# A change to a kernel

A Trainium2 kernel in raw Bass for eight cores. Each change is traced through the code before it is run; then its result is given, and at the end why.

## The inputs

From the reference program:

~~~python
kernel_name = 'mk_recurrent_d1_jaxref_2048_9d3a5e'
def setup_inputs(seed: int = 0):
    np.random.seed(seed)
    _w = jnp.asarray
    def _L0_attn_setup():
        import jax, jax.numpy as jnp
        import numpy as np
        D_HEAD = 64
        WINDOW = 64
        ROPE_BASE = 10000.0
        def _rope(x):
            L, d = (x.shape[-2], x.shape[-1])
            half = d // 2
            inv_freq = 1.0 / ROPE_BASE ** (jnp.arange(half, dtype=jnp.float32) / half)
            ang = jnp.arange(L, dtype=jnp.float32)[:, None] * inv_freq
            cos, sin = (jnp.cos(ang), jnp.sin(ang))
            x1, x2 = (x[..., :half], x[..., half:])
            return jnp.concatenate([x1 * cos - x2 * sin, x1 * sin + x2 * cos], axis=-1)
        key = jax.random.key(seed)
        ks = jax.random.split(key, 4)
        B, L, D, H = (4, 2048, 2048, 2048)
        nh = H // D_HEAD
        S = 16
        u = jax.random.normal(ks[0], (B, L, D), jnp.float32)
        Wqkv = jax.random.normal(ks[1], (3 * H, D), jnp.float32) / np.sqrt(D)
        bqkv = jnp.zeros((3 * H,), jnp.float32)
        Wo = jax.random.normal(ks[2], (D, H), jnp.float32) / np.sqrt(H)
        bo = jnp.zeros((D,), jnp.float32)
        sinks = jax.random.normal(ks[3], (nh, S, D_HEAD), jnp.float32) / np.sqrt(D_HEAD)
        return {'u': u, 'Wqkv': Wqkv, 'bqkv': bqkv, 'Wo': Wo, 'bo': bo, 'sinks': sinks}
    _L0_attn_in = _L0_attn_setup()
    def _L0_ffn_setup():
        import jax, jax.numpy as jnp
        import numpy as np
        HIDDEN = 2048
        INTER = 8192
        BATCH, LOCAL_SEQ = (2, 4096)
        key = jax.random.key(seed)
        k1, k2, k3 = jax.random.split(key, 3)
        h_shard = jax.random.normal(k1, (BATCH, LOCAL_SEQ, HIDDEN), dtype=jnp.float32)
        w_gate_up = jax.random.normal(k2, (2 * INTER, HIDDEN), dtype=jnp.float32) * 0.02
        w_down = jax.random.normal(k3, (HIDDEN, INTER), dtype=jnp.float32) * 0.02
        return {'h_shard': h_shard, 'w_gate_up': w_gate_up, 'w_down': w_down}
    _L0_ffn_in = _L0_ffn_setup()
    _d = {
        "L0_attn_u": _L0_attn_in["u"],
        "L0_attn_Wqkv": _L0_attn_in["Wqkv"],
        "L0_attn_bqkv": _L0_attn_in["bqkv"],
        "L0_attn_Wo": _L0_attn_in["Wo"],
        "L0_attn_bo": _L0_attn_in["bo"],
        "L0_attn_sinks": _L0_attn_in["sinks"],
        "L0_ffn_w_gate_up": _L0_ffn_in["w_gate_up"],
        "L0_ffn_w_down": _L0_ffn_in["w_down"],
    }
    _x0 = _d["L0_attn_u"]
    _d["L0_attn_u"] = jax.random.normal(jax.random.fold_in(jax.random.key(seed), 1), (2, 4096, 2048), dtype=_x0.dtype)
    del _x0
    return _d
~~~

## The kernel

This version passes the check below. Parts that the changes do not touch are left out, as marked.

~~~python
import numpy as np
from contextlib import ExitStack
import concourse.bass as bass
import concourse.mybir as mybir
from concourse.bass_utils import run_bass_kernel_spmd
F32 = mybir.dt.float32
BF16 = mybir.dt.bfloat16
AF = mybir.ActivationFunctionType
OP = mybir.AluOpType
B, L, D = 2, 4096, 2048
NCORE = 8
TOK = 1024
HALO = 64
EXT = TOK + 2 * HALO
NT = EXT // 128
DH, NH, NS = 64, 32, 16
NG = 8
NCH = 64
NEG = -1.0e30
BIG = 3.0e38
SW = 272
NSLOT_RING = 6
LO_CH = 26
CHUNKS = [1, 3, 3, 3, 3, 3, 3, 3, 4, 38]
NPT = 128
LAG = 4
def chunk_base(st):
    return sum(CHUNKS[:st])
def stage_units(st):
    out = []
    ch = list(range(chunk_base(st), chunk_base(st + 1)))
    def chunk():
        if ch:
            c = ch.pop(0)
            out.extend([("g", c, 0), ("g", c, 1), ("u", c, 0), ("u", c, 1)])
    if st == 0:
        for tt in range(NT):
            out.extend([("v", 0, tt), ("v", 1, tt)])
    if st < NG:
        out.extend([("q", st, i) for i in range(4)])
        chunk()
        out.extend([("k", st, i) for i in range(6)])
        chunk()
        if st >= 2:
            out.extend([("v", st, tt) for tt in range(NT)])
    while ch:
        chunk()
    return out
WEIGHT = {"q": 8, "k": 6, "v": 4, "g": 8, "u": 8}
NST = len(CHUNKS)
def steps_of(st):
    if st < 1 or st > NG:
        return 0, 0
    return 16 * (st - 1), 16 * st + (LAG if st == NG else 0)
def steps_after(st, k):
    lo, hi = steps_of(st)
    us = stage_units(st)
    tot = sum(WEIGHT[u[0]] for u in us)
    before = sum(WEIGHT[u[0]] for u in us[:k])
    upto = before + WEIGHT[us[k][0]]
    return range(lo + before * (hi - lo) // tot, lo + upto * (hi - lo) // tot)
def unit_table():
    idx = {}
    for st in range(NST):
        for u in stage_units(st):
            idx[u] = len(idx)
    return idx
UNIT = unit_table()
NU = len(UNIT)
def slot_list():
    slots, end = [], []
    for st in range(NST):
        for kind, x, i in stage_units(st):
            if kind == "v" and i == 0:
                for part in range(2):
                    slots.append(("v", x, part))
                    end.append(UNIT[("v", x, NT - 1)] + 1)
            elif kind == "q" and i % 2 == 0:
                slots.append(("q", x, i // 2))
                end.append(UNIT[("q", x, i + 1)] + 1)
            elif kind == "k" and i % 3 == 0:
                slots.append(("k", x, i // 3))
                end.append(UNIT[("k", x, i + 2)] + 1)
            elif kind in ("g", "u") and i == 0:
                slots.append((kind, x, 0))
                end.append(UNIT[(kind, x, 1)] + 1)
# ... lines 87 to 93 left out
SLOTS, SLOT_END = slot_list()
SLOT = {s: i for i, s in enumerate(SLOTS)}
NSLOT = len(SLOTS)
Q_RANGE = [(0, 512), (512, 512)]
K_RANGE = [(0, 384), (384, 384), (768, 384)]
def build_program():
    nc = bass.Bass("TRN2", target_bir_lowering=False)
    def din(name, shape):
        return nc.dram_tensor(name, shape, F32, kind="ExternalInput").ap()
# ... lines 103 to 109 left out
    d_snk_n = din("sinks_n", [32, 16 * 128])
    d_cos = din("cos_t", [128, EXT])
    d_sin = din("sin_t", [128, EXT])
    d_msk = din("masks", [128, 3 * 288])
    d_id = din("ident", [128, 128])
    d_out = nc.dram_tensor("out_t", [16, 128, TOK], F32, kind="ExternalOutput").ap()
    d_o = nc.dram_tensor("o_scr", [16, 128, TOK], BF16, kind="Internal").ap()
    base = (nc.sbuf_base + 63) // 64 * 64
    top = [base]
    def sb(name, shape, dt, at=None):
        per = int(np.prod(shape[1:])) * (4 if dt == F32 else 2)
        off = top[0] if at is None else at[0]
        t = nc.alloc_sbuf_tensor_at(name, shape, dt, offset=off)
        (top if at is None else at)[0] = off + (per + 31) // 32 * 32
        return t
# ... lines 125 to 138 left out
    hg_at = top[0]
# ... lines 140 to 147 left out
    def hid(c):
        return h_lo[:, c, :] if c < LO_CH else h_hi[:, c - LO_CH, :]
    at = [lo_at]
# ... lines 151 to 153 left out
    at = [hi_at]
    q_pad = [sb(f"q_pad{i}", [128, 2, 2, TOK], BF16, at) for i in range(2)]
    k_c = [sb(f"k_c{i}", [128, 2, EXT], BF16, at) for i in range(2)]
    v_p = [sb(f"v_p{i}", [128, NT, 2, 192], BF16, at) for i in range(2)]
    x1s = sb("x1s", [128, EXT], F32, at)
# ... lines 159 to 161 left out
    xr = [sb(f"xr{i}", [128, 2, 512], BF16, at) for i in range(2)]
    cos_t = sb("cos_sb", [128, EXT], F32, at)
    sin_t = sb("sin_sb", [128, EXT], F32, at)
    sm = [sb(f"sm{i}", [128, 2 * SW], F32, at) for i in range(2)]
    p_bf = [sb(f"p{i}", [128, 2 * SW], BF16, at) for i in range(3)]
    pt_sb = [sb(f"pt{i}", [128, 640], BF16, at) for i in range(2)]
    o_buf = [sb(f"o_buf{i}", [128, TOK], BF16, at) for i in range(2)]
    vb = [sb(f"vb{i}", [128, 256], F32, at) for i in range(2)]
    snk_n = sb("snk_n", [128, 16 * 128], BF16, at)
    snk_t = sb("snk_t", [128, 16 * NS], BF16, at)
    msk = sb("msk", [128, 3 * 288], F32, at)
    att_end = at[0]
    assert att_end <= nc.sbuf_usable_end, (att_end, nc.sbuf_usable_end)
    at = [xn_at]
# ... lines 176 to 178 left out
    at = [hg_at]
    ob = [sb(f"ob{i + 2}", [128, 512], F32, at) for i in range(2)] + ob_x
    at = [rest_at]
    ut = [sb(f"ut{i}", [128, 512], F32, at) for i in range(4)]
    assert at[0] <= nc.sbuf_usable_end
    with ExitStack() as es:
        eg = es.enter_context
        def ps(name, shape, dt):
            return eg(nc.psum_tensor(name, shape, dt))
        bank = [ps(f"bank{i}", [128, 512], F32) for i in range(4)]
        with ExitStack() as ln:
            ps_tr = [ln.enter_context(nc.psum_tensor(f"ps_tr{i}", [128, 8, 128], BF16))
                     for i in range(4)]
        ps_a = ps("ps_a", [128, 512], F32)
        ps_b = ps("ps_b", [128, 512], F32)
        ps_t = ps("ps_t", [128, 1024], BF16)
        ps_o = ps("ps_o", [128, 512], F32)
        def sem(name):
            return eg(nc.semaphore(name))
# ... lines 198 to 208 left out
        s_free = [sem(f"s_free{i}") for i in range(4)]
        s_tab = sem("s_tab")
        s_vb = [sem(f"s_vb{i}") for i in range(2)]
        s_snk = sem("s_snk")
        s_z = sem("s_z")
        s_rope = sem("s_rope")
        s_rel = [sem(f"s_rel{i}") for i in range(2)]
        s_tg = sem("s_tg")
        s_sc = sem("s_sc")
        s_mx = sem("s_mx")
        s_ex = sem("s_ex")
        s_nm = sem("s_nm")
        s_tp = sem("s_tp")
        s_pt = sem("s_pt")
        s_av = sem("s_av")
        s_oe = sem("s_oe")
        s_os = [sem(f"s_os{i}") for i in range(2)]
# ... lines 226 to 232 left out
        def n_ranges(r, p):
            return (r + 2 - p) // 2
        @block.sync
        def _(s):
# ... lines 237 to 239 left out
            s.dma_start(out=vb[0][:], in_=d_vb[0:1, :].broadcast_to([128, 256])).then_inc(s_vb[0], 16)
            s.dma_start(out=vb[1][:], in_=d_vb[1:2, :].broadcast_to([128, 256])).then_inc(s_vb[1], 16)
            for tt in range(4, NT):
                s.wait_ge(s_xn, tt - 3)
                s.dma_start(out=u_tok[tt % 4][:],
                            in_=d_u[tt * 128:(tt + 1) * 128, :]).then_inc(s_u[tt % 4], 16)
            s.dma_start(out=b_qk[:], in_=d_bqk).then_inc(s_tab, 16)
            s.dma_start(out=cos_t[:], in_=d_cos).then_inc(s_tab, 16)
            s.dma_start(out=sin_t[:], in_=d_sin).then_inc(s_tab, 16)
            s.dma_start(out=msk[:], in_=d_msk).then_inc(s_tab, 16)
            s.dma_start(out=bo_pc[:], in_=d_bo).then_inc(s_tab, 16)
            s.wait_ge(s_z, 5)
            for g in range(NG):
                if g >= 2:
                    s.wait_ge(s_sc, 16 * (g - 1))
                for i in range(5):
                    r = 5 * g + i
                    s.wait_ge(s_rope, r + 1)
                    off, ln = Q_RANGE[i] if i < 2 else K_RANGE[i - 2]
                    for x in range(2):
                        for h in range(4):
                            row = 64 * (h % 2) + 32 * x
                            if i < 2:
                                dst = q_pad[g % 2][row:row + 32, h // 2, h % 2, off:off + ln]
                            else:
                                dst = k_c[g % 2][row:row + 32, h // 2, off:off + ln]
                            s.dma_start(out=dst, in_=xr[r % 2][32 * h:32 * h + 32, x, 0:ln]
                                        ).then_inc(s_rel[r % 2], 16)
                if g >= 1 and g + 1 < NG:
                    gn = g + 1
                    n = UNIT[("v", gn - 2, NT - 1)]
                    s.wait_ge(s_free[n % 4], n // 4 + 1)
                    s.dma_start(out=vb[gn % 2][:], in_=d_vb[gn:gn + 1, :].broadcast_to([128, 256])
                                ).then_inc(s_vb[gn % 2], 16)
# ... lines 274 to 292 left out
        def _(g):
# ... lines 294 to 296 left out
            g.memset(v_p[0][:], 0.0).then_inc(s_z, 1)
            g.memset(v_p[1][:], 0.0).then_inc(s_z, 1)
            g.memset(q_pad[0][:], 0.0).then_inc(s_z, 1)
            g.memset(q_pad[1][:], 0.0).then_inc(s_z, 1)
            g.memset(snk_n[:], 0.0).then_inc(s_z, 1)
            g.wait_ge(s_z, 5)
            g.dma_start(out=snk_n[0:32, :], in_=d_snk_n).then_inc(s_snk, 16)
            g.dma_start(out=snk_t[:], in_=d_snk_t).then_inc(s_snk, 16)
            for i in range(NSLOT_RING, NSLOT):
                g.wait_ge(s_mm, SLOT_END[i - NSLOT_RING])
# ... lines 307 to 309 left out
        def _(t):
            t.wait_ge(s_id, 16)
            def weights(kind, x, part):
                i = SLOT[(kind, x, part)]
                t.wait_ge(s_w[i % NSLOT_RING], 16 * (i // NSLOT_RING + 1))
                return ring[i % NSLOT_RING]
            def held(kind, x, part):
                return ring[SLOT[(kind, x, part)] % NSLOT_RING]
            def bank_of(n):
                if n >= 4:
                    t.wait_ge(s_free[n % 4], n // 4)
                return bank[n % 4]
            def values(x, tt):
                wa, wb = (weights if tt == 0 else held)("v", x, 0), (weights if tt == 0 else held)("v", x, 1)
                p = bank_of(UNIT[("v", x, tt)])
                for kc in range(16):
                    w = wa if kc < 8 else wb
                    ins = t.matmul(p[:, 0:256], xn[:, kc, tt * 128:(tt + 1) * 128],
                                   w[:, (kc % 8) * 256:(kc % 8 + 1) * 256],
                                   start=(kc == 0), stop=(kc == 15))
                ins.then_inc(s_mm, 1)
            def project(w, p, lo, ln):
                for kc in range(16):
                    ins = t.matmul(p[:, 0:ln], w[:, kc * 128:(kc + 1) * 128],
                                   xn[:, kc, lo:lo + ln], start=(kc == 0), stop=(kc == 15))
                ins.then_inc(s_mm, 1)
            def scores(j):
                g, pp, qt = j // 16, j // 8 % 2, j % 8
                c = j // 8
                if j % 16 == 0:
                    for p in range(2):
                        t.wait_ge(s_rel[p], 128 * n_ranges(5 * g + 4, p))
                if j >= 1:
                    t.wait_ge(s_mx, j)
                q = [q_pad[g % 2][:, pp, hh, qt * 128:(qt + 1) * 128] for hh in range(2)]
                keys = k_c[g % 2][:, pp, qt * 128:qt * 128 + 256]
                snk = snk_t[:, c * NS:(c + 1) * NS]
                t.matmul(ps_a[:, 0:256], q[0], keys, start=True, stop=True)
                t.matmul(ps_a[:, 256:272], q[0], snk, start=True, stop=True)
                t.matmul(ps_b[:, 16:272], q[1], keys, start=True, stop=True)
                t.matmul(ps_b[:, 0:16], q[1], snk, start=True, stop=True).then_inc(s_sc, 1)
            def transposes(j):
                t.wait_ge(s_nm, j + 1)
                if j >= 1:
                    t.wait_ge(s_pt, j)
                p = p_bf[j % 3]
                for n, col in enumerate((0, 128, 256, 288, 416)):
                    ins = t.transpose(ps_t[:, n * 128:(n + 1) * 128], p[:, col:col + 128], id_bf[:])
                ins.then_inc(s_tp, 1)
            def weighted(j):
                g, pp, qt = j // 16, j // 8 % 2, j % 8
                c = j // 8
                if j % 16 == 0:
                    n = UNIT[("v", g, NT - 1)]
                    t.wait_ge(s_free[n % 4], n // 4 + 1)
                t.wait_ge(s_pt, j + 1)
                if j >= 1:
                    t.wait_ge(s_oe, j)
                pt, v = pt_sb[j % 2], v_p[g % 2]
                o = ps_o[:, 0:128]
                t.matmul(o, v[:, qt, pp, 0:128], pt[:, 0:128], start=True, stop=False)
                t.matmul(o, v[:, qt + 1, pp, 0:128], pt[:, 128:256], start=False, stop=False)
                t.matmul(o, snk_n[:, c * 128:(c + 1) * 128], pt[:, 256:384], start=False, stop=False)
                t.matmul(o, v[:, qt, pp, 64:192], pt[:, 384:512], start=False, stop=False)
                t.matmul(o, v[:, qt + 1, pp, 64:192], pt[:, 512:640], start=False,
                         stop=True).then_inc(s_av, 1)
            for st in range(NST):
                for k, (kind, x, i) in enumerate(stage_units(st)):
# ... lines 378 to 404 left out
                    for j in steps_after(st, k):
                        if j == 0:
                            t.wait_ge(s_snk, 32)
                            t.wait_ge(s_z, 5)
                        if j < NPT:
# ... lines 410 to 414 left out
            for i in range(2):
                n = UNIT[("u", NCH - 1, i)]
                t.wait_ge(s_free[n % 4], n // 4 + 1)
            for oc in range(16):
                n = NU + 4 * oc
# ... lines 420 to 439 left out
        def _(v):
            def statistics(tt):
                v.wait_ge(s_u[tt % 4], 16 * (tt // 4 + 1))
                if tt >= 2:
                    v.wait_ge(s_xn, tt - 1)
                for n in range(4):
                    v.bn_stats(stats[tt % 2][:, n, :], u_tok[tt % 4][:, n * 512:(n + 1) * 512])
                v.drain()
                v.bn_aggr(mv[tt % 2][:], stats[tt % 2][:].rearrange("p a b -> p (a b)"))
                v.drain()
                v.tensor_scalar_add(var[tt % 2][:], mv[tt % 2][:, 1:2], 1e-5).then_inc(s_var, 1)
            def reciprocal_deviation(tt):
                v.wait_ge(s_sq, tt + 1)
                v.reciprocal(rstd[tt % 2][:], sq[tt % 2][:])
                v.drain()
                v.tensor_scalar(nmr[tt % 2][:], mv[tt % 2][:, 0:1], rstd[tt % 2][:], -1.0,
                                OP.mult, OP.mult).then_inc(s_st, 1)
            def first_half(tt):
                v.wait_ge(s_tr, 2 * tt + 1)
                v.tensor_copy(xn[:, 0:8, tt * 128:(tt + 1) * 128],
                              ps_tr[(2 * tt) % 4][:]).then_inc(s_x0, 1)
            def evict_values(x, tt):
                n = UNIT[("v", x, tt)]
                v.wait_ge(s_mm, n + 1)
                if tt == 0:
                    if x < 2:
                        v.wait_ge(s_z, x + 1)
                    v.wait_ge(s_vb[x % 2], 16 * (x // 2 + 1))
                    if x >= 2:
                        v.wait_ge(s_av, 16 * (x - 1))
                dst = v_p[x % 2][:, tt, :, :].rearrange("p a (b c) -> p a b c", b=3)[:, :, 0:3:2, :]
                v.tensor_tensor(dst,
                                bank[n % 4][:, 0:256].rearrange("p (a b c) -> p a b c", a=2, b=2),
                                vb[x % 2][:].rearrange("p (a b c) -> p a b c", a=2, b=2),
                                OP.add).then_inc(s_free[n % 4], 1)
            def rotate(kind, x, i):
                parts = 2 if kind == "q" else 3
                off, ln = (Q_RANGE if kind == "q" else K_RANGE)[i % parts]
                lo = off + HALO if kind == "q" else off
                r = 5 * x + (i % parts) + (0 if kind == "q" else 2)
                n, n1 = UNIT[(kind, x, i)], UNIT[(kind, x, i - parts)]
                col = 4 * x + (1 if kind == "q" else 3)
                cs, sn, x1 = cos_t[:, lo:lo + ln], sin_t[:, lo:lo + ln], x1s[:, off:off + ln]
                p, b2 = bank[n % 4][:, 0:ln], b_qk[:, col:col + 1]
                v.wait_ge(s_mm, n + 1)
                v.drain()
                v.scalar_tensor_tensor(tB[:, 0:ln], p, b2, sn, OP.add, OP.mult)
                v.scalar_tensor_tensor(tC[:, 0:ln], p, b2, cs, OP.add, OP.mult).then_inc(s_free[n % 4], 1)
                v.wait_ge(s_free[n1 % 4], n1 // 4 + 1)
                v.tensor_tensor(tA[:, 0:ln], x1, cs, OP.mult)
                v.tensor_tensor(x1, x1, sn, OP.mult)
                if r >= 2:
                    v.wait_ge(s_rel[r % 2], 128 * (r // 2))
                v.drain()
                v.tensor_tensor(xr[r % 2][:, 0, 0:ln], tA[:, 0:ln], tB[:, 0:ln], OP.subtract)
                v.tensor_tensor(xr[r % 2][:, 1, 0:ln], x1, tC[:, 0:ln], OP.add).then_inc(s_rope, 1)
            def gate(x, i):
                n = UNIT[("g", x, i)]
                v.wait_ge(s_tg, 2 * x + i + 1)
                v.scalar_tensor_tensor(hg[i][:], tg[i][:], 1.0, bank[n % 4][:],
                                       OP.add, OP.mult).then_inc(s_free[n % 4], 1)
            def hidden(x, i, silu):
# ... lines 502 to 511 left out
                else:
                    v.drain()
                    v.scalar_tensor_tensor(dst, hg[i][:], 0.5, bank[n % 4][:],
                                           OP.mult, OP.mult).then_inc(s_free[n % 4], 1)
            def maxima(j):
                v.wait_ge(s_sc, j + 1)
                if j >= 2:
                    v.wait_ge(s_ex, j - 1)
                qt = j % 8
                mo = 288 * (0 if qt == 0 else (2 if qt == 7 else 1))
                v.tensor_tensor_reduce(sm[j % 2][:, 0:SW], ps_a[:, 0:SW], msk[:, mo + 16:mo + 288],
                                       -0.125, BIG, OP.add, OP.min, n2[j % 2][:, 0:1])
                v.tensor_tensor_reduce(sm[j % 2][:, SW:2 * SW], ps_b[:, 0:SW], msk[:, mo:mo + SW],
                                       -0.125, BIG, OP.add, OP.min, n2[j % 2][:, 1:2]).then_inc(s_mx, 1)
            def normalise(j):
                v.wait_ge(s_ex, j + 1)
                v.reciprocal(rc[j % 2][:], rs[j % 3][:])
                v.drain()
                p = p_bf[j % 3]
                v.tensor_scalar_mul(p[:, 0:SW], p[:, 0:SW], rc[j % 2][:, 0:1])
                v.tensor_scalar_mul(p[:, SW:2 * SW], p[:, SW:2 * SW], rc[j % 2][:, 1:2]).then_inc(s_nm, 1)
            def evict_transposes(j):
                v.wait_ge(s_tp, j + 1)
                if j >= 2:
                    v.wait_ge(s_av, j - 1)
                v.tensor_copy(pt_sb[j % 2][:], ps_t[:, 0:640]).then_inc(s_pt, 1)
# ... lines 538 to 550 left out
            for st in range(NST):
                for k, (kind, x, i) in enumerate(stage_units(st)):
# ... lines 553 to 560 left out
                    for j in steps_after(st, k):
# ... lines 562 to 565 left out
                        if 3 <= j < NPT + 3:
                            evict_transposes(j - 3)
            for m in range(32):
# ... lines 569 to 574 left out
                v.scalar_tensor_tensor(ob[m % 4][:], bank[n % 4][:], bo_pc[:, oc:oc + 1], tg[hf][:],
                                       OP.add, OP.mult).then_inc(s_free[n % 4], 1)
                v.wait_ge(s_ut[m % 4], 16 * (m // 4 + 1))
                v.drain()
                v.tensor_tensor(ob[m % 4][:], ob[m % 4][:], ut[m % 4][:], OP.add).then_inc(s_ob, 1)
        @block.scalar
        def _(sc):
            def deviation(tt):
                sc.wait_ge(s_var, tt + 1)
                sc.activation(sq[tt % 2][:], var[tt % 2][:], AF.Sqrt).then_inc(s_sq, 1)
            def normal(tt):
                sc.wait_ge(s_st, tt + 1)
                if tt >= 2:
                    sc.wait_ge(s_tr, 2 * (tt - 1))
                sc.activation(xn_tok[tt % 2][:], u_tok[tt % 4][:], AF.Identity,
                              bias=nmr[tt % 2][:], scale=rstd[tt % 2][:]).then_inc(s_xn, 1)
            def second_half(tt):
                sc.wait_ge(s_tr, 2 * tt + 2)
                sc.activation(xn[:, 8:16, tt * 128:(tt + 1) * 128], ps_tr[(2 * tt + 1) % 4][:],
                              AF.Copy).then_inc(s_x1, 1)
            def first_features(kind, x, i):
                parts = 2 if kind == "q" else 3
                off, ln = (Q_RANGE if kind == "q" else K_RANGE)[i]
                n = UNIT[(kind, x, i)]
                col = 4 * x + (0 if kind == "q" else 2)
                sc.wait_ge(s_mm, n + 1)
                if i == 0 and (x or kind == "k"):
                    sc.wait_ge(s_rope, 5 * x + (0 if kind == "q" else 2))
                sc.activation(x1s[:, off:off + ln], bank[n % 4][:, 0:ln], AF.Identity,
                              bias=b_qk[:, col:col + 1]).then_inc(s_free[n % 4], 1)
            def gate(x, i, silu):
                n = UNIT[("g", x, i)]
                sc.wait_ge(s_mm, n + 1)
                if x >= 1:
                    m = UNIT[("u", x - 1, i)]
                    sc.wait_ge(s_free[m % 4], m // 4 + 1)
                if silu:
                    sc.activation(tg[i][:], bank[n % 4][:], AF.Silu).then_inc(s_free[n % 4], 1)
                else:
                    sc.activation(tg[i][:], bank[n % 4][:], AF.Tanh, scale=0.5).then_inc(s_tg, 1)
            def exponentials(j):
                sc.wait_ge(s_mx, j + 1)
                if j >= 3:
                    sc.wait_ge(s_tp, j - 2)
                for hh in range(2):
                    cols = slice(hh * SW, (hh + 1) * SW)
                    ins = sc.activation(p_bf[j % 3][:, cols], sm[j % 2][:, cols], AF.Exp,
                                        bias=n2[j % 2][:, hh:hh + 1], scale=-1.0,
                                        accum_out=rs[j % 3][:, hh:hh + 1])
                ins.then_inc(s_ex, 1)
            def evict_weighted(j):
                c, qt = j // 8, j % 8
                sc.wait_ge(s_av, j + 1)
                if qt == 0 and c >= 2:
                    sc.wait_ge(s_os[c % 2], 16 * (c // 2))
                sc.activation(o_buf[c % 2][:, qt * 128:(qt + 1) * 128], ps_o[:, 0:128],
                              AF.Copy).then_inc(s_oe, 1)
                if qt == 7:
                    sc.wait_ge(s_oe, j + 1)
                    sc.dma_start(out=d_o[c], in_=o_buf[c % 2][:]).then_inc(s_os[c % 2], 16)
            deviation(0)
            normal(0)
# ... lines 637 to 642 left out
            for st in range(NST):
                for k, (kind, x, i) in enumerate(stage_units(st)):
# ... lines 645 to 648 left out
                    for j in steps_after(st, k):
                        if 1 <= j < NPT + 1:
                            exponentials(j - 1)
                        if 4 <= j < NPT + 4:
                            evict_weighted(j - 4)
            for m in range(32):
                oc, hf = m // 2, m % 2
                n = NU + 4 * oc + hf
                sc.wait_ge(s_mm, NU + 10 * oc + 7 + hf)
                if m >= 2:
                    q = NU + 4 * (oc - 1) + 2 + hf
                    sc.wait_ge(s_free[q % 4], q // 4 + 1)
                sc.activation(tg[hf][:], bank[n % 4][:], AF.Silu).then_inc(s_free[n % 4], 1)
                sc.drain().then_inc(s_gs, 1)
    mybir.codegen_inst_isa_subclasses(nc)
    return nc
def _prep_inputs(L0_attn_u, L0_attn_Wqkv, L0_attn_bqkv, L0_attn_Wo, L0_attn_bo,
# ... lines 666 to 672 left out
    sinks = np.asarray(L0_attn_sinks, dtype=f)
    Wgu = np.asarray(L0_ffn_w_gate_up, dtype=f)
    Wd = np.asarray(L0_ffn_w_down, dtype=f)
    def rows_of(g, x):
        return np.concatenate([np.arange(64 * h + 32 * x, 64 * h + 32 * x + 32)
                               for h in range(4 * g, 4 * g + 4)])
    def stationary(W):
        return W.reshape(128, 16, 128).transpose(2, 1, 0).reshape(128, 2048)
    w_slots = np.empty((NSLOT, 128, 2048), f)
    for n, (kind, x, part) in enumerate(SLOTS):
        if kind == "v":
            W = Wqkv[4096 + 256 * x:4096 + 256 * (x + 1), 1024 * part:1024 * (part + 1)]
            w_slots[n] = W.reshape(256, 8, 128).transpose(2, 1, 0).reshape(128, 2048)
        elif kind in ("q", "k"):
            w_slots[n] = stationary(Wqkv[(0 if kind == "q" else 2048) + rows_of(x, part)])
        elif kind in ("g", "u"):
# ... lines 689 to 702 left out
    sinks_n = np.zeros((32, 16 * 128), f)
    for c in range(16):
        for hh in range(2):
            sk = sinks[2 * c + hh]
            sinks_t[64 * hh:64 * hh + 64, c * NS:(c + 1) * NS] = sk.T
            sinks_n[16 * hh:16 * hh + 16, c * 128 + 64 * hh:c * 128 + 64 * hh + 64] = sk
    ident = np.eye(128, dtype=f)
# ... lines 710 to 713 left out
    for c in range(NCORE):
        b, q4 = c // 4, c % 4
        start = q4 * TOK
        u_ext = np.zeros((EXT, D), f)
        lo, hi = max(0, start - HALO), min(L, start + TOK + HALO)
# ... lines 719 to 722 left out
        cos_t = np.ascontiguousarray(np.tile(np.cos(ang).astype(f), (4, 1)))
        sin_t = np.ascontiguousarray(np.tile(np.sin(ang).astype(f), (4, 1)))
        ii, jj = np.arange(128)[:, None], np.arange(256)[None, :]
        masks = np.zeros((128, 3, 288), f)
        for v in range(3):
            mm = np.where((jj >= ii) & (jj <= ii + 128), 0.0, NEG).astype(f)
            if v == 0 and q4 == 0:
                mm[:, 0:64] = NEG
            if v == 2 and q4 == 3:
                mm[:, 192:256] = NEG
            masks[:, v, 16:272] = mm
        in_maps.append(dict(
            u_ext=u_ext, u_t=u_t, w_slots=w_slots, b_qk=b_qk, v_bias=v_bias, bo_pc=bo_pc,
            sinks_t=sinks_t, sinks_n=sinks_n, cos_t=cos_t, sin_t=sin_t,
            masks=np.ascontiguousarray(masks.reshape(128, 3 * 288)), ident=ident))
    return in_maps
def kernel(L0_attn_u, L0_attn_Wqkv, L0_attn_bqkv, L0_attn_Wo, L0_attn_bo,
           L0_attn_sinks, L0_ffn_w_gate_up, L0_ffn_w_down):
    in_maps = _prep_inputs(L0_attn_u, L0_attn_Wqkv, L0_attn_bqkv, L0_attn_Wo,
                           L0_attn_bo, L0_attn_sinks, L0_ffn_w_gate_up,
                           L0_ffn_w_down)
    nc = build_program()
    res = run_bass_kernel_spmd(nc, in_maps, core_ids=list(range(NCORE)))
    out = np.empty((B, L, D), np.float32)
    for c in range(NCORE):
        b, q4 = c // 4, c % 4
        out[b, q4 * TOK:(q4 + 1) * TOK] = res.results[c]["out_t"].reshape(D, TOK).T
    return out
~~~

## The check

Each version is built for the chip and then run in the instruction-level simulator with its race detector on. The run must end, and the outputs must be finite and agree with the reference within bounds. A version can fail by a data race, a semaphore race, a deadlock, NaN or inf, wrong values, a read of memory that it has not written, or a refusal by the build. The simulator fills memory that was never written with NaN and refuses most reads of bytes that still belong to an earlier tile.

## Change 1, to the kernel above

~~~diff
--- before.py
+++ after.py
@@ -18,10 +18,10 @@
 NCH = 64
 NEG = -1.0e30
 BIG = 3.0e38
-SW = 272
+SW = 208
 NSLOT_RING = 6
-LO_CH = 26
-CHUNKS = [1, 3, 3, 3, 3, 3, 3, 3, 4, 38]
+LO_CH = 23
+CHUNKS = [2, 4, 2, 2, 2, 2, 2, 2, 5, 41]
 NPT = 128
 LAG = 4
 def chunk_base(st):
@@ -29,22 +29,25 @@
 def stage_units(st):
     out = []
     ch = list(range(chunk_base(st), chunk_base(st + 1)))
-    def chunk():
-        if ch:
-            c = ch.pop(0)
-            out.extend([("g", c, 0), ("g", c, 1), ("u", c, 0), ("u", c, 1)])
+    halves = [(kind, c) for c in ch for kind in ("g", "u")]
+    def half_chunk():
+        if halves:
+            kind, c = halves.pop(0)
+            out.extend([(kind, c, 0), (kind, c, 1)])
     if st == 0:
         for tt in range(NT):
             out.extend([("v", 0, tt), ("v", 1, tt)])
     if st < NG:
-        out.extend([("q", st, i) for i in range(4)])
-        chunk()
-        out.extend([("k", st, i) for i in range(6)])
-        chunk()
+        for i in range(2):
+            out.extend([("q", st, i), ("q", st, i + 2)])
+            half_chunk()
+        for i in range(3):
+            out.extend([("k", st, i), ("k", st, i + 3)])
+            half_chunk()
         if st >= 2:
             out.extend([("v", st, tt) for tt in range(NT)])
-    while ch:
-        chunk()
+    while halves:
+        half_chunk()
     return out
 WEIGHT = {"q": 8, "k": 6, "v": 4, "g": 8, "u": 8}
 NST = len(CHUNKS)
@@ -55,10 +58,9 @@
 def steps_after(st, k):
     lo, hi = steps_of(st)
     us = stage_units(st)
-    tot = sum(WEIGHT[u[0]] for u in us)
-    before = sum(WEIGHT[u[0]] for u in us[:k])
-    upto = before + WEIGHT[us[k][0]]
-    return range(lo + before * (hi - lo) // tot, lo + upto * (hi - lo) // tot)
+    w = [0 if i < 2 else WEIGHT[u[0]] for i, u in enumerate(us)]
+    tot, before = sum(w), sum(w[:k])
+    return range(lo + before * (hi - lo) // tot, lo + (before + w[k]) * (hi - lo) // tot)
 def unit_table():
     idx = {}
     for st in range(NST):
@@ -71,19 +73,19 @@
     slots, end = [], []
     for st in range(NST):
         for kind, x, i in stage_units(st):
-            if kind == "v" and i == 0:
-                for part in range(2):
-                    slots.append(("v", x, part))
-                    end.append(UNIT[("v", x, NT - 1)] + 1)
-            elif kind == "q" and i % 2 == 0:
-                slots.append(("q", x, i // 2))
-                end.append(UNIT[("q", x, i + 1)] + 1)
-            elif kind == "k" and i % 3 == 0:
-                slots.append(("k", x, i // 3))
-                end.append(UNIT[("k", x, i + 2)] + 1)
-            elif kind in ("g", "u") and i == 0:
-                slots.append((kind, x, 0))
-                end.append(UNIT[(kind, x, 1)] + 1)
+            if kind == "v":
+                use = [("v", x, 0), ("v", x, 1)]
+            elif kind == "q":
+                use = [("q", x, i // 2)]
+            elif kind == "k":
+                use = [("k", x, i // 3)]
+            else:
+                use = [(kind, x, 0)]
+            for w in use:
+                if w not in slots:
+                    slots.append(w)
+                    end.append(0)
+                end[slots.index(w)] = UNIT[(kind, x, i)] + 1
     for oc in range(16):
         for s in range(4):
             slots.append(("d", oc, s))
@@ -107,10 +109,10 @@
     d_vb = din("v_bias", [NG, 256])
     d_bo = din("bo_pc", [128, 16])
     d_snk_t = din("sinks_t", [128, 16 * NS])
-    d_snk_n = din("sinks_n", [32, 16 * 128])
+    d_snk_n = din("sinks_n", [16, NG * 256])
     d_cos = din("cos_t", [128, EXT])
     d_sin = din("sin_t", [128, EXT])
-    d_msk = din("masks", [128, 3 * 288])
+    d_msk = din("masks", [128, 608])
     d_id = din("ident", [128, 128])
     d_out = nc.dram_tensor("out_t", [16, 128, TOK], F32, kind="ExternalOutput").ap()
     d_o = nc.dram_tensor("o_scr", [16, 128, TOK], BF16, kind="Internal").ap()
@@ -152,10 +154,12 @@
     xn_tok = [sb(f"xn_tok{i}", [128, D], BF16, at) for i in range(2)]
     assert at[0] <= hi_at
     at = [hi_at]
-    q_pad = [sb(f"q_pad{i}", [128, 2, 2, TOK], BF16, at) for i in range(2)]
+    q_pad = [sb(f"q_pad{i}", [128, 2, 16, 128], BF16, at) for i in range(2)]
     k_c = [sb(f"k_c{i}", [128, 2, EXT], BF16, at) for i in range(2)]
-    v_p = [sb(f"v_p{i}", [128, NT, 2, 192], BF16, at) for i in range(2)]
-    x1s = sb("x1s", [128, EXT], F32, at)
+    v_t = [sb(f"v_t{i}", [128, NT, 256], BF16, at) for i in range(2)]
+    v_lo = [sb(f"v_lo{i}", [128, NT, 256], BF16, at) for i in range(2)]
+    v_up = [sb(f"v_up{i}", [128, NT, 256], BF16, at) for i in range(2)]
+    x1s = [sb(f"x1s{i}", [128, 512], F32, at) for i in range(2)]
     tA = sb("tA", [128, 512], F32, at)
     tB = sb("tB", [128, 512], F32, at)
     tC = sb("tC", [128, 512], F32, at)
@@ -164,12 +168,12 @@
     sin_t = sb("sin_sb", [128, EXT], F32, at)
     sm = [sb(f"sm{i}", [128, 2 * SW], F32, at) for i in range(2)]
     p_bf = [sb(f"p{i}", [128, 2 * SW], BF16, at) for i in range(3)]
-    pt_sb = [sb(f"pt{i}", [128, 640], BF16, at) for i in range(2)]
+    pt_sb = [sb(f"pt{i}", [128, 512], BF16, at) for i in range(2)]
     o_buf = [sb(f"o_buf{i}", [128, TOK], BF16, at) for i in range(2)]
     vb = [sb(f"vb{i}", [128, 256], F32, at) for i in range(2)]
-    snk_n = sb("snk_n", [128, 16 * 128], BF16, at)
+    snk_n = sb("snk_n", [16, NG * 256], BF16, [hg_at])
     snk_t = sb("snk_t", [128, 16 * NS], BF16, at)
-    msk = sb("msk", [128, 3 * 288], F32, at)
+    msk = sb("msk", [128, 608], F32, at)
     att_end = at[0]
     assert att_end <= nc.sbuf_usable_end, (att_end, nc.sbuf_usable_end)
     at = [xn_at]
@@ -189,8 +193,7 @@
         with ExitStack() as ln:
             ps_tr = [ln.enter_context(nc.psum_tensor(f"ps_tr{i}", [128, 8, 128], BF16))
                      for i in range(4)]
-        ps_a = ps("ps_a", [128, 512], F32)
-        ps_b = ps("ps_b", [128, 512], F32)
+        ps_s = [ps(f"ps_s{i}", [128, 512], F32) for i in range(2)]
         ps_t = ps("ps_t", [128, 1024], BF16)
         ps_o = ps("ps_o", [128, 512], F32)
         def sem(name):
@@ -222,6 +225,7 @@
         s_pt = sem("s_pt")
         s_av = sem("s_av")
         s_oe = sem("s_oe")
+        s_vs = [sem(f"s_vs{i}") for i in range(2)]
         s_os = [sem(f"s_os{i}") for i in range(2)]
         s_ol = sem("s_ol")
         s_ut = [sem(f"s_ut{i}") for i in range(4)]
@@ -248,7 +252,21 @@
             s.dma_start(out=sin_t[:], in_=d_sin).then_inc(s_tab, 16)
             s.dma_start(out=msk[:], in_=d_msk).then_inc(s_tab, 16)
             s.dma_start(out=bo_pc[:], in_=d_bo).then_inc(s_tab, 16)
-            s.wait_ge(s_z, 5)
+            s.wait_ge(s_snk, 32)
+            def value_halves(g):
+                n = UNIT[("v", g, NT - 1)]
+                s.wait_ge(s_free[n % 4], n // 4 + 1)
+                if g >= 2:
+                    s.wait_ge(s_av, 16 * (g - 1))
+                snk = snk_n[:, g * 256:(g + 1) * 256].rearrange("p (o f) -> p o f", o=1)
+                snk = snk.broadcast_to([16, NT, 256])
+                s.dma_start(out=v_lo[g % 2][0:64], in_=v_t[g % 2][0:64]).then_inc(s_vs[g % 2], 16)
+                s.dma_start(out=v_lo[g % 2][64:80], in_=snk).then_inc(s_vs[g % 2], 16)
+                s.dma_start(out=v_up[g % 2][16:80], in_=v_t[g % 2][64:128]).then_inc(s_vs[g % 2], 16)
+                s.dma_start(out=v_up[g % 2][0:16], in_=snk).then_inc(s_vs[g % 2], 16)
+            value_halves(0)
+            value_halves(1)
+            s.wait_ge(s_z, 2)
             for g in range(NG):
                 if g >= 2:
                     s.wait_ge(s_sc, 16 * (g - 1))
@@ -259,12 +277,16 @@
                     for x in range(2):
                         for h in range(4):
                             row = 64 * (h % 2) + 32 * x
+                            src = xr[r % 2][32 * h:32 * h + 32, x, 0:ln]
                             if i < 2:
-                                dst = q_pad[g % 2][row:row + 32, h // 2, h % 2, off:off + ln]
+                                col = 64 * (h % 2)
+                                dst = q_pad[g % 2][row:row + 32, h // 2, 8 * i:8 * i + 8, col:col + 64]
+                                src = src.rearrange("p (b q) -> p b q", q=64)
                             else:
                                 dst = k_c[g % 2][row:row + 32, h // 2, off:off + ln]
-                            s.dma_start(out=dst, in_=xr[r % 2][32 * h:32 * h + 32, x, 0:ln]
-                                        ).then_inc(s_rel[r % 2], 16)
+                            s.dma_start(out=dst, in_=src).then_inc(s_rel[r % 2], 16)
+                if g >= 2:
+                    value_halves(g)
                 if g >= 1 and g + 1 < NG:
                     gn = g + 1
                     n = UNIT[("v", gn - 2, NT - 1)]
@@ -294,13 +316,9 @@
             g.dma_start(out=id_bf[:], in_=d_id).then_inc(s_id, 16)
             for i in range(NSLOT_RING):
                 g.dma_start(out=ring[i][:], in_=d_w[i]).then_inc(s_w[i], 16)
-            g.memset(v_p[0][:], 0.0).then_inc(s_z, 1)
-            g.memset(v_p[1][:], 0.0).then_inc(s_z, 1)
             g.memset(q_pad[0][:], 0.0).then_inc(s_z, 1)
             g.memset(q_pad[1][:], 0.0).then_inc(s_z, 1)
-            g.memset(snk_n[:], 0.0).then_inc(s_z, 1)
-            g.wait_ge(s_z, 5)
-            g.dma_start(out=snk_n[0:32, :], in_=d_snk_n).then_inc(s_snk, 16)
+            g.dma_start(out=snk_n[:], in_=d_snk_n).then_inc(s_snk, 16)
             g.dma_start(out=snk_t[:], in_=d_snk_t).then_inc(s_snk, 16)
             for i in range(NSLOT_RING, NSLOT):
                 g.wait_ge(s_mm, SLOT_END[i - NSLOT_RING])
@@ -339,39 +357,40 @@
                 if j % 16 == 0:
                     for p in range(2):
                         t.wait_ge(s_rel[p], 128 * n_ranges(5 * g + 4, p))
-                if j >= 1:
-                    t.wait_ge(s_mx, j)
-                q = [q_pad[g % 2][:, pp, hh, qt * 128:(qt + 1) * 128] for hh in range(2)]
-                keys = k_c[g % 2][:, pp, qt * 128:qt * 128 + 256]
+                if j >= 2:
+                    t.wait_ge(s_mx, j - 1)
+                q = [q_pad[g % 2][:, pp, 2 * qt + b, :] for b in range(2)]
+                key = [k_c[g % 2][:, pp, (2 * qt + b) * 64:(2 * qt + b) * 64 + 192] for b in range(2)]
                 snk = snk_t[:, c * NS:(c + 1) * NS]
-                t.matmul(ps_a[:, 0:256], q[0], keys, start=True, stop=True)
-                t.matmul(ps_a[:, 256:272], q[0], snk, start=True, stop=True)
-                t.matmul(ps_b[:, 16:272], q[1], keys, start=True, stop=True)
-                t.matmul(ps_b[:, 0:16], q[1], snk, start=True, stop=True).then_inc(s_sc, 1)
+                ps = ps_s[j % 2]
+                t.matmul(ps[:, 0:192], q[0], key[0], start=True, stop=True)
+                t.matmul(ps[:, 192:208], q[0], snk, start=True, stop=True)
+                t.matmul(ps[:, 208:224], q[1], snk, start=True, stop=True)
+                t.matmul(ps[:, 224:416], q[1], key[1], start=True, stop=True).then_inc(s_sc, 1)
             def transposes(j):
                 t.wait_ge(s_nm, j + 1)
                 if j >= 1:
                     t.wait_ge(s_pt, j)
                 p = p_bf[j % 3]
-                for n, col in enumerate((0, 128, 256, 288, 416)):
+                for n, col in enumerate((0, 128, 208, 288)):
                     ins = t.transpose(ps_t[:, n * 128:(n + 1) * 128], p[:, col:col + 128], id_bf[:])
                 ins.then_inc(s_tp, 1)
             def weighted(j):
                 g, pp, qt = j // 16, j // 8 % 2, j % 8
-                c = j // 8
                 if j % 16 == 0:
                     n = UNIT[("v", g, NT - 1)]
                     t.wait_ge(s_free[n % 4], n // 4 + 1)
+                    t.wait_ge(s_vs[g % 2], 64 * (g // 2 + 1))
                 t.wait_ge(s_pt, j + 1)
-                if j >= 1:
+                if j >= 2 and j % 2 == 0:
                     t.wait_ge(s_oe, j)
-                pt, v = pt_sb[j % 2], v_p[g % 2]
-                o = ps_o[:, 0:128]
-                t.matmul(o, v[:, qt, pp, 0:128], pt[:, 0:128], start=True, stop=False)
-                t.matmul(o, v[:, qt + 1, pp, 0:128], pt[:, 128:256], start=False, stop=False)
-                t.matmul(o, snk_n[:, c * 128:(c + 1) * 128], pt[:, 256:384], start=False, stop=False)
-                t.matmul(o, v[:, qt, pp, 64:192], pt[:, 384:512], start=False, stop=False)
-                t.matmul(o, v[:, qt + 1, pp, 64:192], pt[:, 512:640], start=False,
+                pt = pt_sb[j % 2]
+                f = slice(pp * 128, (pp + 1) * 128)
+                o = [ps_o[:, (2 * (j % 2) + b) * 128:(2 * (j % 2) + b + 1) * 128] for b in range(2)]
+                t.matmul(o[0], v_t[g % 2][:, qt, f], pt[:, 0:128], start=True, stop=False)
+                t.matmul(o[0], v_lo[g % 2][0:80, qt + 1, f], pt[0:80, 128:256], start=False, stop=True)
+                t.matmul(o[1], v_up[g % 2][0:80, qt, f], pt[0:80, 256:384], start=True, stop=False)
+                t.matmul(o[1], v_t[g % 2][:, qt + 1, f], pt[:, 384:512], start=False,
                          stop=True).then_inc(s_av, 1)
             for st in range(NST):
                 for k, (kind, x, i) in enumerate(stage_units(st)):
@@ -405,7 +424,7 @@
                     for j in steps_after(st, k):
                         if j == 0:
                             t.wait_ge(s_snk, 32)
-                            t.wait_ge(s_z, 5)
+                            t.wait_ge(s_z, 2)
                         if j < NPT:
                             scores(j)
                         if 3 <= j < NPT + 3:
@@ -462,15 +481,10 @@
                 n = UNIT[("v", x, tt)]
                 v.wait_ge(s_mm, n + 1)
                 if tt == 0:
-                    if x < 2:
-                        v.wait_ge(s_z, x + 1)
                     v.wait_ge(s_vb[x % 2], 16 * (x // 2 + 1))
                     if x >= 2:
                         v.wait_ge(s_av, 16 * (x - 1))
-                dst = v_p[x % 2][:, tt, :, :].rearrange("p a (b c) -> p a b c", b=3)[:, :, 0:3:2, :]
-                v.tensor_tensor(dst,
-                                bank[n % 4][:, 0:256].rearrange("p (a b c) -> p a b c", a=2, b=2),
-                                vb[x % 2][:].rearrange("p (a b c) -> p a b c", a=2, b=2),
+                v.tensor_tensor(v_t[x % 2][:, tt, :], bank[n % 4][:, 0:256], vb[x % 2][:],
                                 OP.add).then_inc(s_free[n % 4], 1)
             def rotate(kind, x, i):
                 parts = 2 if kind == "q" else 3
@@ -479,7 +493,7 @@
                 r = 5 * x + (i % parts) + (0 if kind == "q" else 2)
                 n, n1 = UNIT[(kind, x, i)], UNIT[(kind, x, i - parts)]
                 col = 4 * x + (1 if kind == "q" else 3)
-                cs, sn, x1 = cos_t[:, lo:lo + ln], sin_t[:, lo:lo + ln], x1s[:, off:off + ln]
+                cs, sn, x1 = cos_t[:, lo:lo + ln], sin_t[:, lo:lo + ln], x1s[r % 2][:, 0:ln]
                 p, b2 = bank[n % 4][:, 0:ln], b_qk[:, col:col + 1]
                 v.wait_ge(s_mm, n + 1)
                 v.drain()
@@ -518,10 +532,12 @@
                 if j >= 2:
                     v.wait_ge(s_ex, j - 1)
                 qt = j % 8
-                mo = 288 * (0 if qt == 0 else (2 if qt == 7 else 1))
-                v.tensor_tensor_reduce(sm[j % 2][:, 0:SW], ps_a[:, 0:SW], msk[:, mo + 16:mo + 288],
+                m0 = 0 if qt == 0 else 208
+                m1 = 400 if qt == 7 else 192
+                v.tensor_tensor_reduce(sm[j % 2][:, 0:SW], ps_s[j % 2][:, 0:SW], msk[:, m0:m0 + SW],
                                        -0.125, BIG, OP.add, OP.min, n2[j % 2][:, 0:1])
-                v.tensor_tensor_reduce(sm[j % 2][:, SW:2 * SW], ps_b[:, 0:SW], msk[:, mo:mo + SW],
+                v.tensor_tensor_reduce(sm[j % 2][:, SW:2 * SW], ps_s[j % 2][:, SW:2 * SW],
+                                       msk[:, m1:m1 + SW],
                                        -0.125, BIG, OP.add, OP.min, n2[j % 2][:, 1:2]).then_inc(s_mx, 1)
             def normalise(j):
                 v.wait_ge(s_ex, j + 1)
@@ -530,11 +546,6 @@
                 p = p_bf[j % 3]
                 v.tensor_scalar_mul(p[:, 0:SW], p[:, 0:SW], rc[j % 2][:, 0:1])
                 v.tensor_scalar_mul(p[:, SW:2 * SW], p[:, SW:2 * SW], rc[j % 2][:, 1:2]).then_inc(s_nm, 1)
-            def evict_transposes(j):
-                v.wait_ge(s_tp, j + 1)
-                if j >= 2:
-                    v.wait_ge(s_av, j - 1)
-                v.tensor_copy(pt_sb[j % 2][:], ps_t[:, 0:640]).then_inc(s_pt, 1)
             statistics(0)
             reciprocal_deviation(0)
             for tt in range(NT):
@@ -563,8 +574,6 @@
                             maxima(j)
                         if 2 <= j < NPT + 2:
                             normalise(j - 2)
-                        if 3 <= j < NPT + 3:
-                            evict_transposes(j - 3)
             for m in range(32):
                 oc, hf = m // 2, m % 2
                 n = NU + 4 * oc + 2 + hf
@@ -598,9 +607,10 @@
                 n = UNIT[(kind, x, i)]
                 col = 4 * x + (0 if kind == "q" else 2)
                 sc.wait_ge(s_mm, n + 1)
-                if i == 0 and (x or kind == "k"):
-                    sc.wait_ge(s_rope, 5 * x + (0 if kind == "q" else 2))
-                sc.activation(x1s[:, off:off + ln], bank[n % 4][:, 0:ln], AF.Identity,
+                r = 5 * x + i + (0 if kind == "q" else 2)
+                if r >= 2:
+                    sc.wait_ge(s_rope, r - 1)
+                sc.activation(x1s[r % 2][:, 0:ln], bank[n % 4][:, 0:ln], AF.Identity,
                               bias=b_qk[:, col:col + 1]).then_inc(s_free[n % 4], 1)
             def gate(x, i, silu):
                 n = UNIT[("g", x, i)]
@@ -622,13 +632,21 @@
                                         bias=n2[j % 2][:, hh:hh + 1], scale=-1.0,
                                         accum_out=rs[j % 3][:, hh:hh + 1])
                 ins.then_inc(s_ex, 1)
+            def evict_transposes(j):
+                sc.wait_ge(s_tp, j + 1)
+                if j >= 2:
+                    sc.wait_ge(s_av, j - 1)
+                sc.activation(pt_sb[j % 2][:], ps_t[:, 0:512], AF.Copy).then_inc(s_pt, 1)
             def evict_weighted(j):
                 c, qt = j // 8, j % 8
                 sc.wait_ge(s_av, j + 1)
-                if qt == 0 and c >= 2:
+                if qt == 1 and c >= 2:
                     sc.wait_ge(s_os[c % 2], 16 * (c // 2))
-                sc.activation(o_buf[c % 2][:, qt * 128:(qt + 1) * 128], ps_o[:, 0:128],
-                              AF.Copy).then_inc(s_oe, 1)
+                for hh in range(2):
+                    rows = slice(64 * hh, 64 * hh + 64)
+                    src = ps_o[rows, :].rearrange("p (b h q) -> p b h q", h=2, q=64)[:, :, hh, :]
+                    dst = o_buf[c % 2][rows, (qt - 1) * 128:(qt + 1) * 128].rearrange("p (b q) -> p b q", q=64)
+                    sc.activation(dst, src, AF.Copy).then_inc(s_oe, 1)
                 if qt == 7:
                     sc.wait_ge(s_oe, j + 1)
                     sc.dma_start(out=d_o[c], in_=o_buf[c % 2][:]).then_inc(s_os[c % 2], 16)
@@ -649,7 +667,9 @@
                     for j in steps_after(st, k):
                         if 1 <= j < NPT + 1:
                             exponentials(j - 1)
-                        if 4 <= j < NPT + 4:
+                        if 3 <= j < NPT + 3:
+                            evict_transposes(j - 3)
+                        if 4 <= j < NPT + 4 and j % 2 == 1:
                             evict_weighted(j - 4)
             for m in range(32):
                 oc, hf = m // 2, m % 2
@@ -700,12 +720,11 @@
     v_bias = np.ascontiguousarray(bqkv[4096:].reshape(NG, 256))
     bo_pc = np.ascontiguousarray(bo.reshape(16, 128).T)
     sinks_t = np.empty((128, 16 * NS), f)
-    sinks_n = np.zeros((32, 16 * 128), f)
+    sinks_n = np.ascontiguousarray(sinks.transpose(1, 0, 2).reshape(NS, NH * DH))
     for c in range(16):
         for hh in range(2):
             sk = sinks[2 * c + hh]
             sinks_t[64 * hh:64 * hh + 64, c * NS:(c + 1) * NS] = sk.T
-            sinks_n[16 * hh:16 * hh + 16, c * 128 + 64 * hh:c * 128 + 64 * hh + 64] = sk
     ident = np.eye(128, dtype=f)
     _lg = f(np.log(10000.0))
     _ex = (np.arange(32, dtype=f) / f(32)).astype(f)
@@ -722,19 +741,19 @@
         ang = (inv32[:, None] * pos.astype(f)).astype(f).astype(np.float64)
         cos_t = np.ascontiguousarray(np.tile(np.cos(ang).astype(f), (4, 1)))
         sin_t = np.ascontiguousarray(np.tile(np.sin(ang).astype(f), (4, 1)))
-        ii, jj = np.arange(128)[:, None], np.arange(256)[None, :]
-        masks = np.zeros((128, 3, 288), f)
-        for v in range(3):
-            mm = np.where((jj >= ii) & (jj <= ii + 128), 0.0, NEG).astype(f)
-            if v == 0 and q4 == 0:
-                mm[:, 0:64] = NEG
-            if v == 2 and q4 == 3:
-                mm[:, 192:256] = NEG
-            masks[:, v, 16:272] = mm
+        ii, jj = np.arange(64)[:, None], np.arange(192)[None, :]
+        mid = np.where((jj >= ii) & (jj <= ii + 128), 0.0, NEG).astype(f)
+        first, last = mid.copy(), mid.copy()
+        if q4 == 0:
+            first[:, 0:64] = NEG
+        if q4 == 3:
+            last[:, 128:192] = NEG
+        gap = np.zeros((64, NS), f)
+        masks = np.tile(np.concatenate([first, gap, mid, gap, last], axis=1), (2, 1))
         in_maps.append(dict(
             u_ext=u_ext, u_t=u_t, w_slots=w_slots, b_qk=b_qk, v_bias=v_bias, bo_pc=bo_pc,
             sinks_t=sinks_t, sinks_n=sinks_n, cos_t=cos_t, sin_t=sin_t,
-            masks=np.ascontiguousarray(masks.reshape(128, 3 * 288)), ident=ident))
+            masks=np.ascontiguousarray(masks), ident=ident))
     return in_maps
 def kernel(L0_attn_u, L0_attn_Wqkv, L0_attn_bqkv, L0_attn_Wo, L0_attn_bo,
            L0_attn_sinks, L0_ffn_w_gate_up, L0_ffn_w_down):
~~~

### Trace

1. The diff, hunk by hunk.
- Constants: `SW` 272 to 208, `LO_CH` 26 to 23, new `CHUNKS`.
- `stage_units`: q and k units come in pairs, with half chunks between them.
- `steps_after`: the first two units of a stage get weight 0. `slot_list`: the end is the last use.
- DRAM and SBUF: `sinks_n` [16, 2048], `masks` [128, 608], `q_pad` [128,2,16,128], `v_t`/`v_lo`/`v_up` for `v_p`, two `x1s`, smaller `pt_sb`. `snk_n` [16, 2048] moves to `[hg_at]`.
- PSUM: `ps_s[0..1]` for `ps_a`, `ps_b`; `ps_o` uses all 512 columns.
- Sync: `value_halves` on `s_vs`; blocked q copies. Pool: two memsets left, `s_z` reaches 2.
- PE: new `scores`, four transposes, `weighted` with K=80. DVE: plain value eviction, new mask offsets. ACT: takes `evict_transposes`, evicts pairs of `weighted`.
- Host: sinks and masks.

2. Constants. Chunks before stage 9 are 2+4+12+5 = 23, equal to `LO_CH`; 41 more give 64.

3. Ring order. A stage with 2 chunks, from stage 2 on, gives slots q0,q1,g,u,k0,k1,g',u',v0,v1. Slot g' waits for q0's end, next-stage q0 waits for k0's end, both before their use. In stage 1, slot 10 (g3) waits for k0, which ends after k pair 2. No cycle. Part of `slot_list` is left out; the printed part agrees.

4. Score geometry. For b=0 the columns are keys 0..191, sinks 192..207; for b=1, sinks 208..223, keys 224..415. `m0` is 0 (first,gap) or 208 (mid,gap); `m1` is 192 (gap,mid) or 400:608 (gap,last). First halo is keys 0:64 of qt=0,b=0; last halo is keys 128:192 of qt=7,b=1, starting at 960, hence 1088. These agree with the row layout (h, q) and `np.tile(..., (2, 1))`.

5. Transposes. Column 128:256 has keys 128..191 in rows 0..63 and sinks in 64..79; `v_lo` has `v_t[0:64]` and sinks in 64:80. Column 208:336 has sinks in rows 0..15 and keys 0..63 in 16..79; `v_up` matches. Column 288:416 is keys 64..191, all of tile qt+1. Only 80 rows of the halves are read, and the four DMAs write exactly those.

6. Could two groups in `ps_o` spoil each other? The o[0] group ends before o[1] opens with `start=True`. The Trainium skill's PSUM page says that start clears bits, not data, so finished columns survive.

7. Counts. `evict_weighted` runs for j=1,3,..,127 and adds 2 each time: after j=1 `s_oe`=2, which `weighted(2)` awaits; after 127 it is 128. At qt=7 the wait `j + 1` is met by both copies. `s_os` is awaited at qt=1, before the first write of that buffer. `ps_s`: `scores(2)` waits `s_mx`>=1, so `maxima(0)` is done.

8. Does moving `evict_transposes` to ACT close a cycle? At step j ACT needs `transposes(j-3)`, issued by PE by its step j, which needs `s_pt` j-3 from ACT step j-1. `exponentials(j-1)` needs `s_mx` j. No cycle. `pt_sb` reuse waits on `s_av` j-1.

9. `x1s`. `first_features` for r waits `s_rope` >= r-1, so rotation r-2 has finished with the same buffer. Order q0,q2,q1,q3 makes r=0,1 alternate. Closed.

10. `value_halves`. For g=2 it waits v(2,8) and `s_av` 16. In stage 2 the v units begin after weight 116 of 152, 12 steps in; `weighted(15)` comes at step 19, the fourth step. No deadlock. `evict_values(x)` waits `s_av` 16(x-1), and PE passed `s_vs` before those, so `v_t` is not overwritten under the DMA. `s_vs` needs 4x16=64 per group. The printed lines of `evict_values` suffice.

11. Space. Value buffers go from 13824 to 27648 bytes (+13824). Savings: x1s 512, sm 1024, p_bf 768, pt_sb 512, msk 1024, snk_n 4096: net +5888. `LO_CH` appears to take 3x2048 = 6144 bytes off the low part, net -256. This fits only because `snk_n` left the area.

12. Who else owns `hg_at`? `snk_n = sb("snk_n", [16, NG * 256], BF16, [hg_at])` takes 4096 bytes of partitions 0..15 there. `hg_at = top[0]` precedes left-out allocations; the marker's name and the later reuse for two [128,512] F32 `ob` tiles, also 4096 bytes, indicate `hg[0]` and `hg[1]`. The allocation line itself is not printed. `ob` is used only in the last loop over `m`, when `hg` is dead; `snk_n` is not such a tenant.

13. Lifetimes. `snk_n` is written once by `g.dma_start(out=snk_n[:], in_=d_snk_n)` and read by `value_halves(0)` to `value_halves(7)`, the last in stage 7. DVE `gate` writes `hg[i][:]` on the Tanh path. Which stages use Tanh is left out, but Tanh shares the Exp set by the Trainium skill's ScalarE page, and Silu is the other branch; the attention stages 1 to 8 are the natural place for it.

14. Is there an order? The `value_halves(2)` DMA of `snk` starts after v(2,8) is evicted. In stage 3, DVE evicts q units and then g of the first half chunk, writing `hg[0]`. `gate` waits only on `s_tg`, and ACT's gate waits on `s_mm` and `s_free`; none waits for `s_vs`. Rotation waits on `s_rel` up to there are for copies that Sync issued before `value_halves(2)`. So read and write of the same bytes are unordered. Earlier stage writes are also ordered before later reads, so sinks would be replaced by gate values too.

15. Other places. K=80 operands start at partition 0. ACT reads rows 64:128 at start 64. Sync waits `s_z` 2 before q copies, and `s_snk` 32 before reading sinks. All close.

16. Weighing. Geometry, counts and queues hold. The one fault is `snk_n` laid over the live gate scratch: an unordered DMA read against a DVE write, with wrong sinks behind it. The detector should meet the race before outputs are compared. The doubt lies in the unprinted allocation at `hg_at` and the Tanh stage choice. The forecast is a data race.

Verdict before the run: it fails with a data race (chance of passing: 32 in 100).

### Result

The version failed with a data race.

~~~text
RaceCondition: Single-core race (core 0)
WRITE(hg0_73) without proper synchronization with prior op READ(snk_n_114) that updates s_vs0 to 64, but this WRITE only waited on s_vs0 >= 0. The prior op is SDMA packets on HWDGE queue of SP (qSPDynamicHW) engines 0,1,2,3,4,5,6,7,8,9,10,11,12,13,14,15 (#19 on engine 0).
Prior Instruction I-155 :  SP DMACopy out=[dt.bfloat16@v_up0_92_set:[[2304, 16], [256, 9], [1, 256]]] in=[dt.bfloat16@snk_n_114_set:[[2048, 16], [0, 9], [1, 256]]] queue=qSPDynamicHW mode=Copy oob_is_err=True cce_op=AluOpType.bypass single_packet=False ant_dge_precooked=False  update:S[s_vs0]+=16
Current Instruction I-13532 : DVE TensorScalarPtr out=[dt.float32@hg0_73_set:[[512, 128], [1, 512]]] in=[dt.float32@tg0_71_set:[[512, 128], [1, 512]], 1, dt.float32@bank0_set:[[512, 128], [1, 512]]] op0=AluOpType.add reverse0=False op1=AluOpType.mult reverse1=False apply_transpose=False is_tensor_scalar_addr=False is_scalar_tensor_tensor=True is_tensor_tensor_scan=False negate_second_output=False  update:S[s_free0]++1
~~~

## Trying a fix

Steps 12 to 14 found this fault: `snk_n_114` and `hg0_73` share `hg_at`. The message's pair is already the first one: `value_halves(0)` takes `s_vs0` to 64 while reading the sinks into `v_up0_92`, and the DVE `gate` write waited only for 0.

~~~diff
--- before.py
+++ after.py
@@ -172,5 +172,5 @@
     o_buf = [sb(f"o_buf{i}", [128, TOK], BF16, at) for i in range(2)]
     vb = [sb(f"vb{i}", [128, 256], F32, at) for i in range(2)]
-    snk_n = sb("snk_n", [16, NG * 256], BF16, [hg_at])
+    snk_n = v_lo[0][80:96, 0:NG, :]
     snk_t = sb("snk_t", [128, 16 * NS], BF16, at)
     msk = sb("msk", [128, 608], F32, at)
@@ -259,6 +259,5 @@
                 if g >= 2:
                     s.wait_ge(s_av, 16 * (g - 1))
-                snk = snk_n[:, g * 256:(g + 1) * 256].rearrange("p (o f) -> p o f", o=1)
-                snk = snk.broadcast_to([16, NT, 256])
+                snk = snk_n[:, g:g + 1, :].broadcast_to([16, NT, 256])
                 s.dma_start(out=v_lo[g % 2][0:64], in_=v_t[g % 2][0:64]).then_inc(s_vs[g % 2], 16)
                 s.dma_start(out=v_lo[g % 2][64:80], in_=snk).then_inc(s_vs[g % 2], 16)
@@ -319,5 +318,5 @@
             g.memset(q_pad[0][:], 0.0).then_inc(s_z, 1)
             g.memset(q_pad[1][:], 0.0).then_inc(s_z, 1)
-            g.dma_start(out=snk_n[:], in_=d_snk_n).then_inc(s_snk, 16)
+            g.dma_start(out=snk_n, in_=d_snk_n.rearrange("p (g f) -> p g f", f=256)).then_inc(s_snk, 16)
             g.dma_start(out=snk_t[:], in_=d_snk_t).then_inc(s_snk, 16)
             for i in range(NSLOT_RING, NSLOT):
~~~

The sinks move to partitions 80 to 95 of `v_lo[0]`, which no copy writes and no matmul reads; eight rows of 256 fit in its nine, so no space is added. The later `h_hi` writes likely follow PE's `s_vs` waits. The new risks are the rearranged DRAM source and a build that rejects the view. A second fault in score or eviction order may have been hidden, but the recounted waits close. Chance of passing: 77 in 100.

The patched version passed the check.

The run confirms that the check passes with the sinks in rows 80 to 95 of `v_lo[0]`; the patched version was not run on a chip. The patch cures the fault and adds no wait. It gives up only the placement at `[hg_at]`. The forecast's "which no copy writes" is false of the sink load, `g.dma_start(out=snk_n`, which writes those rows once. Its word on `h_hi` was a guess at left-out lines.

## Why change 1 failed

The rule, from the message, is that a write must be ordered after the completion of a prior DMA read of the same bytes. Before the change `snk_n` had its own space in the attention area, so no gate write could meet its readers.

By the code, a chip would be harmed too (not run): DVE's tanh-path gates before the eviction of v(2,8) write `hg[0]` over sinks that `value_halves(2)` and `value_halves(3)` still read, and nothing reloads them. Which stages take that path is inferred, since those lines are left out.

The trace in hindsight. The forecast before the first run was right, by the right cause. Step 12 found the overlap and step 14 the missing wait.

Step 3 is false in "slot 10 (g3)": counted within stage 1, slot 10 is g5 and g3 is slot 6; counted globally, slot 10 is g1. The no-cycle conclusion is unaffected.

Step 13's guess "stages 1 to 8 are the natural place" missed stage 0. The reported write went through bank 0: `g(0,0)` is unit 20 and `g(1,0)` unit 28, both on that bank, while the stage 1 gates into `hg[0]` use bank 2. So the write is likely one of those two. PE's first wait for 64 on `s_vs[0]` comes only in `weighted(0)`, in stage 1. Step 14 therefore traced `value_halves(2)` against stage 3, a pair no run shows.

Steps 12 and 13 rested on left-out lines. The failing run settles that `hg[0]` overlaps `snk_n` and that the tanh-path gate writes it with no wait for the sink read.

To carry over. When a table is moved onto another buffer's bytes, list every later read of the table and the first write of the other tenant after the table's load, and require that those reads, DMA reads included, are complete before that write, for example by a direct wait, through a chain of other waits or, where one engine's own compute both reads and writes, by an explicit drain.
